# A change to a kernel

A Trainium2 kernel in raw Bass. Each change is traced through the code before it is run; then its result is given, and at the end why.

## The inputs

From the reference program:

~~~python
kernel_name = 'mk_rec_standalone_d1_rec_r8_ae1014'
_drawn_inputs = setup_inputs
def setup_inputs(seed: int=0):
    np.random.seed(seed)
    _w = jnp.asarray
    def _rec_inputs():
        import jax
        import jax.numpy as jnp
        _rk = jax.random.key(seed)
        r_x0 = -0.000520686 + 1.00062 * jax.random.normal(jax.random.fold_in(_rk, 1), (2048, 32, 32), jnp.float32)
        return r_x0
    r_x0 = _rec_inputs()
    def _L0_rec_setup():
        import jax, jax.numpy as jnp
        import numpy as np
        B, M, D = (256, 32, 32)
        H1, H2 = (128, 64)
        def _cin_layer(x0, x, kernel):
            m = x0.shape[1]
            h_prev = x.shape[1]
            W = kernel.reshape(m, h_prev, kernel.shape[1])
            return jnp.einsum('bmd,bhd,mho->bod', x0, x, W)
        key = jax.random.key(seed)
        ks = jax.random.split(key, 5)
        x0 = jax.random.normal(ks[0], (B, M, D), dtype=jnp.float32)
        k1 = jax.random.normal(ks[1], (M * M, M), dtype=jnp.float32) * 0.05
        k2 = jax.random.normal(ks[2], (M * M, H1), dtype=jnp.float32) * 0.05
        k3 = jax.random.normal(ks[3], (M * H1, H2), dtype=jnp.float32) * 0.05
        kf = jax.random.normal(ks[4], (M + H1 + H2, 1), dtype=jnp.float32) * 0.05
        return {'x0': x0, 'k1': k1, 'k2': k2, 'k3': k3, 'kf': kf}
    _L0_rec_all = _L0_rec_setup()
    _L0_rec_in = {k: v for k, v in _L0_rec_all.items() if k in ('k1', 'k2', 'k3', 'kf')}
    del _L0_rec_all
    return {'r_x0': r_x0, 'L0_rec_k1': _L0_rec_in['k1'], 'L0_rec_k2': _L0_rec_in['k2'], 'L0_rec_k3': _L0_rec_in['k3'], 'L0_rec_kf': _L0_rec_in['kf']}
def setup_inputs(seed=0):
    import zlib
    import numpy as np
    out = dict(_drawn_inputs(seed))
    spreads = {}
    factors = {}
    for name, (base, spread) in spreads.items():
        noise = np.random.default_rng([zlib.crc32(name.encode()), seed]).standard_normal(out[name].shape)
        drawn = base * np.exp(spread * noise) if base else spread * noise
        out[name] = jnp.asarray(drawn.astype(out[name].dtype))
    for name, factor in factors.items():
        out[name] = (out[name] * factor).astype(out[name].dtype)
    return out
~~~

## The kernel

This version passes the check below.

~~~python
from contextlib import ExitStack
import numpy as np
import concourse.bass as bass
from concourse import mybir
F32 = mybir.dt.float32
BF16 = mybir.dt.bfloat16
ALU = mybir.AluOpType
ACT = mybir.ActivationFunctionType
AX = mybir.AxisListType
B, M, D = 2048, 32, 32
H1, H2 = 128, 64
G = M
Q = 4
P = Q * M
CHUNK = 512
CHUNKS = 4
SLAB = CHUNKS * CHUNK
SLABS = B * D // SLAB
PAIR = SLAB // 2
BCH = CHUNK // D
WRAP = 2 * M
NBUF = 4
PARTS = 3
K3_PARTS = 2
ZERO, A, B_, C = (0, 0), (9, 2), (6, 6), (7, 8)
UV, UW, VW, WW = range(4)
TILES = 4
FIRST = {UV: (ZERO, A), UW: (ZERO, B_), VW: (A, C), WW: (B_, C)}
SECOND = {UW: (ZERO, C), VW: (A, B_)}
HALFWAY = slice((Q - 1) * M, P)
def index(pair, q, i):
    return tuple((i + first + step * q) % M for first, step in pair)
def rows_of_tables():
    orders = [[index(FIRST[t], q, i) for q in range(Q) for i in range(M)] for t in range(TILES)]
    rows = [[a * M + c for a, c in o] for o in orders] + [[c * M + a for a, c in o] for o in orders]
    return np.array(rows + [[(p % M) * (M + 1) for p in range(P)]])
def selections():
    pick = np.zeros((M, Q, M), np.float32)
    fold = np.zeros((Q, M, M), np.float32)
    home, fix = {}, np.zeros((P, 2, 2, P), np.float32)
    for q in range(Q):
        for i in range(M):
            for m in index((B_, C), q, i):
                pick[m, q, i] += 1
                fold[q, i, m] += 1
            for n, t in enumerate((UV, WW)):
                home[frozenset(index(FIRST[t], q, i))] = (n, q * M + i)
    for source, t in enumerate((UW, VW)):
        for q in range(Q):
            for i in range(M):
                n, row = home[frozenset(index(SECOND[t], q, i))]
                fix[q * M + i, n, source, row] += 1
    return (np.tile(pick.reshape(M, P), (CHUNKS, 1)),
            np.concatenate([fix.reshape(P, 4 * P), fold.reshape(P, M)], axis=1))
def last_of(kf3):
    kz = np.zeros((P, 3 * M), np.float32)
    kz[0:H2, M] = kz[H2:, M + 1] = kf3
    kz[:, 2 * M:] = np.tile(np.eye(M, dtype=np.float32), (Q, 1))
    return kz
def wait(engine, semaphore, value):
    if not isinstance(value, int) or value > 0:
        engine.wait_ge(semaphore, value)
def cin_kernel(nc, u_rows, v_rows, x_chunks, k1g, k2t, k3p, kz, kf, pick, fixes, out, t_tab):
    with ExitStack() as ctx:
        def sb(name, shape, dt=F32):
            return ctx.enter_context(nc.sbuf_tensor(name, shape, dt))
        def pb(name, shape):
            return ctx.enter_context(nc.psum_tensor(name, shape, F32))
        def sem(name):
            return ctx.enter_context(nc.semaphore(name))
        us = [sb(f"u_{n}", [P, SLAB]) for n in range(NBUF)]
        vs = [sb(f"v_{n}", [P, SLAB]) for n in range(NBUF)]
        xc = [sb(f"xc_{n}", [P, CHUNK]) for n in range(NBUF)]
        split = [sb(f"split_{p}", [P, PARTS, CHUNK], BF16) for p in range(2)]
        low = [sb(f"low_{p}", [P, CHUNK]) for p in range(2)]
        feat = [sb(f"feat_{p}", [P, SLAB]) for p in range(2)]
        prod = [sb(f"prod_{p}", [P, TILES, SLAB]) for p in range(2)]
        ysb = [sb(f"ysb_{p}", [P, CHUNK]) for p in range(2)]
        xy = [sb(f"xy_{p}", [P, CHUNK]) for p in range(2)]
        k3s = us[NBUF - 1][:].rearrange("p (k h) -> p k h", h=H1)
        k2s = vs[NBUF - 1][:, 0:M * G]
        kzs = sb("kzs", [P, 3 * M])
        vts = sb("vts", [P, H1])
        idle = sb("idle", [P, CHUNK], BF16)
        vk = sb("vk", [H1, M + 1])
        ts = sb("ts", [M + 1, M * G])
        k1s = sb("k1s", [P, 2 * TILES + 1, G])
        tl = sb("tl", [P, TILES, G])
        tr = sb("tr", [P, TILES, G])
        td = sb("td", [M, G])
        w = sb("w", [P, TILES, 2 * G])
        wf = sb("wf", [P, G])
        kf1 = sb("kf1", [P, 1])
        pick32 = sb("pick32", [P, P])
        picks = sb("picks", [P, P], BF16)
        fixs = sb("fixs", [P, 4 * P + M])
        ones = sb("ones", [P, CHUNKS])
        sums = sb("sums", [P, SLABS * BCH])
        result = sb("result", [CHUNKS, SLABS * BCH])
        acc = [[pb(f"acc_{p}_{h}", [P, CHUNK]) for h in range(2)] for p in range(2)]
        rot = pb("rot", [P, SLAB])
        vt_ps, v_ps = acc[0][1][:, 0:H1], acc[1][1][:, 0:M]
        t_ps = [acc[0][1][2 * M * n:2 * M * n + M + 1, :] for n in range(2)]
        fixes_ps = [acc[1][h][:, 0:2 * G].rearrange("p (n g) -> p n g", g=G) for h in range(2)]
        fold_ps = [acc[1][0][2 * M:3 * M, 2 * G:3 * G], acc[1][1][0:M, 2 * G:3 * G]]
        k2_in, kf2_in, kf1_in = (sem(n) for n in ("k2_in", "kf2_in", "kf1_in"))
        kz_in, k3_in = sem("kz_in"), [sem(f"k3_in{n}") for n in range(K3_PARTS)]
        pick_in, fix_in, k1_in = sem("pick_in"), sem("fix_in"), sem("k1_in")
        first_in = [sem(f"first_in{half}") for half in range(2)]
        uv_in = [sem(f"uv_in{n}") for n in range(NBUF)]
        xc_in = [sem(f"xc_in{n}") for n in range(NBUF)]
        feat_in = [sem(f"feat_in{p}") for p in range(2)]
        t_out, t_in, td_in, lin_in = (
            sem(n) for n in ("t_out", "t_in", "td_in", "lin_in"))
        stored = sem("stored")
        cleared, idle_ready, ones_ready = sem("cleared"), sem("idle_ready"), sem("ones_ready")
        vt_ready, vts_ready, v_done, v_ready = (sem(n) for n in ("vt_ready", "vts_ready", "v_done", "v_ready"))
        t_ready, ts_ready = sem("t_ready"), sem("ts_ready")
        w_ready = [sem(f"w_ready{h}") for h in range(2)]
        fix_ready = [sem(f"fix_ready{h}") for h in range(2)]
        fixed = [sem(f"fixed{h}") for h in range(2)]
        fold_ready = [sem(f"fold_ready{h}") for h in range(2)]
        wf_ready = [sem(f"wf_ready{h}") for h in range(2)]
        picks_ready = sem("picks_ready")
        high_ready, mid_ready = sem("high_ready"), sem("mid_ready")
        low_ready, split_ready = sem("low_ready"), sem("split_ready")
        first_split = sem("first_split")
        rot_ready = sem("rot_ready")
        uv_ready = sem("uv_ready")
        squares_ready = sem("squares_ready")
        products_ready = sem("products_ready")
        feat_ready = sem("feat_ready")
        acc_ready = sem("acc_ready")
        y_ready = sem("y_ready")
        xy_ready = sem("xy_ready")
        sums_ready = sem("sums_ready")
        logits_ready, result_ready = sem("logits_ready"), [sem(f"result_ready{n}") for n in range(2)]
        block = ctx.enter_context(nc.Block())
        def rows_of(x, s, rows, columns, first=0, width=None):
            return bass.AP(tensor=x.tensor, offset=s * (P * columns) + first,
                           ap=[[columns, rows], [1, width or columns]])
        def table(left, right, count=Q):
            (a, da), (c, dc) = left, right
            return bass.AP(tensor=t_tab.tensor, offset=(a * WRAP + c) * G,
                           ap=[[(da * WRAP + dc) * G, count], [(WRAP + 1) * G, M], [1, G]])
        def store_t(engine, copy):
            engine.dma_start(whole[copy * M:(copy + 1) * M, :].rearrange("p (copy n) -> p copy n", copy=2),
                             ts[0:M, :].rearrange("p (one n) -> p one n", one=1).to_broadcast([M, 2, M * G])
                             ).then_inc(t_out, 16)
        def pair(n):
            return slice(n * PAIR, (n + 1) * PAIR)
        def chunk(c):
            return slice(c * CHUNK, (c + 1) * CHUNK)
        def quad(c):
            return slice(c * M, (c + 1) * M)
        whole = t_tab.rearrange("p m g -> p (m g)")
        K3_COUNT = M // 2 // K3_PARTS
        LOGIT_PARTS = [(0, SLABS - 1), (SLABS - 1, SLABS)]
        @block.sync
        def _(sp):
            def load_xc(s, n):
                sp.dma_start(xc[n][:], rows_of(x_chunks, s, P, CHUNK)).then_inc(xc_in[n], 16)
            def load(s, n):
                sp.dma_start(us[n][:], rows_of(u_rows, s, P, SLAB)).then_inc(uv_in[n], 16)
                sp.dma_start(vs[n][:], rows_of(v_rows, s, P, SLAB)).then_inc(uv_in[n], 16)
            for n in range(K3_PARTS):
                ks = slice(n * K3_COUNT, (n + 1) * K3_COUNT)
                sp.dma_start(k3s[:, ks, :], k3p[:, ks, :]).then_inc(k3_in[n], 16)
            load_xc(0, 0)
            sp.dma_start(k2s, k2t).then_inc(k2_in, 16)
            load_xc(1, 1)
            sp.dma_start(k1s[:], k1g).then_inc(k1_in, 16)
            for half in (1, 0):
                for r, x in ((us, u_rows), (vs, v_rows)):
                    sp.dma_start(r[0][:, pair(half)], rows_of(x, 0, P, SLAB, half * PAIR, PAIR)
                                 ).then_inc(first_in[half], 16)
                if half == 1:
                    sp.dma_start(fixs[:], fixes).then_inc(fix_in, 16)
            load_xc(2, 2)
            load(1, 1)
            sp.wait_ge(t_out, 32)
            sp.dma_start(tl[:, UW, :], table(*FIRST[UW])).then_inc(t_in, 16)
            sp.dma_start(tr[:, UW, :], table(*FIRST[UW][::-1])).then_inc(t_in, 16)
            sp.dma_start(tl[:, WW, :], table(*FIRST[WW])).then_inc(t_in, 16)
            sp.dma_start(tr[:, WW, :], table(*FIRST[WW][::-1])).then_inc(t_in, 16)
            load(2, 2)
            load_xc(3, 3)
            load(3, 3)
            def fetch(s, n):
                if isinstance(s, int) and s < NBUF + 2:
                    sp.wait_ge(first_split, s - NBUF + 1)
                else:
                    sp.wait_ge(split_ready, s - NBUF - 1)
                load_xc(s, n)
                read = 4 * (s - NBUF + 1)
                sp.wait_ge(uv_ready, read)
                sp.wait_ge(products_ready, read)
                sp.wait_ge(feat_ready, s - NBUF + 1)
                load(s, n)
            for n in range(NBUF):
                fetch(NBUF + n, n)
            with sp.Fori(2, SLABS // NBUF) as it:
                for n in range(NBUF):
                    fetch(NBUF * it + n, n)
            for n, (s0, s1) in enumerate(LOGIT_PARTS):
                sp.wait_ge(result_ready[n], 1)
                sp.dma_start(bass.AP(tensor=out.tensor, offset=s0 * CHUNKS * BCH,
                                     ap=[[BCH, CHUNKS], [CHUNKS * BCH, s1 - s0], [1, BCH]]),
                             result[:, s0 * BCH:s1 * BCH].rearrange("c (s n) -> c s n", n=BCH)).then_inc(stored, 16)
            sp.wait_ge(stored, 32)
        @block.scalar
        def _(act):
            def square_w(s, p, n):
                nc.scalar.activation(prod[p][:, WW, pair(n)], rot[:, pair(n)], ACT.Square).then_inc(squares_ready, 1)
            def square_fields(s, p, n):
                wait(act, acc_ready, s - 1)
                nc.scalar.activation(feat[p][:], us[n][:], ACT.Square).then_inc(feat_ready, 1)
            def place_fields(s, p):
                fields = bass.AP(tensor=u_rows.tensor, offset=s * (P * SLAB), ap=[[SLAB, M], [1, SLAB]])
                act.wait_ge(feat_ready, s + 1)
                act.dma_start(feat[p][quad(1), :], fields).then_inc(feat_in[p], 16)
            def split_high(s, p, n):
                wait(act, rot_ready, s - 1)
                nc.scalar.activation(split[p][:, 0, :], xc[n][:], ACT.Copy).then_inc(high_ready, 1)
            def split_mid(s, p):
                act.wait_ge(low_ready, s + 1)
                nc.scalar.activation(split[p][:, 1, :], low[p][:], ACT.Copy).then_inc(mid_ready, 1)
            def take_y(s, p):
                act.wait_ge(acc_ready, s + 1)
                wait(act, xy_ready, s - 1)
                nc.scalar.activation(ysb[p][:], acc[p][1][:], ACT.Identity, bias=kf1[:]).then_inc(y_ready, 1)
            act.dma_start(kzs[:], kz).then_inc(kz_in, 16)
            act.dma_start(vk[:, M:M + 1], kf[M:M + H1, :]).then_inc(kf2_in, 16)
            act.dma_start(kf1[:], bass.AP(tensor=kf.tensor, offset=0, ap=[[0, CHUNKS], [1, M], [1, 1]])
                          ).then_inc(kf1_in, 16)
            act.dma_start(pick32[:], pick).then_inc(pick_in, 16)
            act.wait_ge(xc_in[0], 16)
            split_high(0, 0, 0)
            act.wait_ge(xc_in[1], 16)
            split_high(1, 1, 1)
            split_mid(0, 0)
            act.wait_ge(t_ready, 1)
            nc.scalar.copy(ts[:, CHUNK:], t_ps[1]).then_inc(ts_ready, 1)
            act.wait_ge(ts_ready, 2)
            store_t(act, 0)
            store_t(act, 1)
            split_mid(1, 1)
            act.wait_ge(rot_ready, 1)
            square_w(0, 0, 0)
            act.wait_ge(products_ready, 2)
            square_w(0, 0, 1)
            act.wait_ge(xc_in[2], 16)
            split_high(2, 0, 2)
            act.wait_ge(t_out, 32)
            act.dma_start(tl[:, VW, :], table(*FIRST[VW])).then_inc(t_in, 16)
            act.wait_ge(cleared, 2)
            act.dma_start(tr[0:HALFWAY.start, VW, :], table(*FIRST[VW][::-1], count=Q - 1)).then_inc(t_in, 16)
            act.dma_start(tl[:, UV, :], table(*FIRST[UV])).then_inc(t_in, 16)
            act.dma_start(tr[:, UV, :], table(*FIRST[UV][::-1])).then_inc(t_in, 16)
            act.wait_ge(cleared, 1)
            act.dma_start(wf[quad(1), :], ts[M:M + 1, :]).then_inc(lin_in, 16)
            for half in range(2):
                act.wait_ge(first_in[half], 32)
            split_mid(2, 0)
            square_fields(0, 0, 0)
            place_fields(0, 0)
            act.wait_ge(kf1_in, 16)
            def step(it, n):
                s = NBUF * it + n
                p, q = n % 2, (n + 1) % 2
                if not isinstance(s, int) or s >= 1:
                    take_y(s - 1, q)
                if not isinstance(s, int) or s + 1 < SLABS:
                    act.wait_ge(rot_ready, s + 2)
                    wait(act, acc_ready, s)
                    square_w(s + 1, q, 0)
                    m, turn = (n + 1) % NBUF, it + (n + 1) // NBUF
                    wait(act, uv_in[m], 32 * turn + (32 if m else 0))
                    if not isinstance(s, int) or 1 <= s < SLABS - 2:
                        after = (n + 2) % NBUF
                        act.wait_ge(xc_in[after], 16 * (it + (n + 2) // NBUF + 1))
                        split_high(s + 2, p, after)
                    square_fields(s + 1, q, m)
                    act.wait_ge(products_ready, 4 * (s + 1) + 2)
                    square_w(s + 1, q, 1)
                    place_fields(s + 1, q)
                    if not isinstance(s, int) or 1 <= s < SLABS - 2:
                        split_mid(s + 2, p)
            for n in range(NBUF):
                step(0, n)
            with act.Fori(1, SLABS // NBUF - 1) as it:
                for n in range(NBUF):
                    step(it, n)
            for n in range(NBUF):
                step(SLABS // NBUF - 1, n)
            take_y(SLABS - 1, (SLABS - 1) % 2)
            s0, s1 = LOGIT_PARTS[0]
            act.wait_ge(logits_ready, 1)
            nc.scalar.copy(result[:, s0 * BCH:s1 * BCH], rot[0:CHUNKS, s0 * BCH:s1 * BCH]).then_inc(result_ready[0], 1)
        @block.gpsimd
        def _(pool):
            def multiply_uv(p, n, half):
                nc.gpsimd.tensor_tensor(prod[p][:, UV, pair(half)], us[n][:, pair(half)], vs[n][:, pair(half)],
                                        ALU.mult).then_inc(uv_ready, 2)
            def split_rest(s, p, n):
                pool.wait_ge(high_ready, s + 1)
                nc.gpsimd.tensor_tensor(low[p][:], xc[n][:], split[p][:, 0, :], ALU.subtract).then_inc(low_ready, 1)
                pool.wait_ge(mid_ready, s + 1)
                nc.gpsimd.tensor_tensor(split[p][:, 2, :], low[p][:], split[p][:, 1, :], ALU.subtract
                                        ).then_inc(split_ready, 1)
            def add_tables(h, left, right):
                nc.gpsimd.tensor_tensor(w[:, :, h * G:(h + 1) * G], left, right, ALU.add).then_inc(w_ready[h], 1)
            pool.wait_ge(k1_in, 16)
            add_tables(0, k1s[:, 0:TILES, :], k1s[:, TILES:2 * TILES, :])
            pool.wait_ge(first_in[1], 32)
            multiply_uv(0, 0, 1)
            pool.wait_ge(first_in[0], 32)
            multiply_uv(0, 0, 0)
            pool.wait_ge(t_out, 32)
            pool.dma_start(td[:], bass.AP(tensor=t_tab.tensor, offset=0,
                                          ap=[[(WRAP + 1) * G, M], [1, G]])).then_inc(td_in, 16)
            split_rest(2, 0, 2)
            pool.wait_ge(t_in, 16 * 8)
            add_tables(1, tl[:], tr[:])
            def step(it, n):
                s = NBUF * it + n
                if isinstance(s, int) and s + 1 == SLABS:
                    return
                m, turn = (n + 1) % NBUF, it + (n + 1) // NBUF
                wait(pool, uv_in[m], 32 * turn + (32 if m else 0))
                wait(pool, acc_ready, s)
                for half in range(2):
                    multiply_uv((n + 1) % 2, m, half)
                if not isinstance(s, int) or 1 <= s < SLABS - 2:
                    split_rest(s + 2, n % 2, (n + 2) % NBUF)
            for n in range(NBUF):
                step(0, n)
            with pool.Fori(1, SLABS // NBUF - 1) as it:
                for n in range(NBUF):
                    step(it, n)
            for n in range(NBUF):
                step(SLABS // NBUF - 1, n)
        @block.vector
        def _(dve):
            nc.vector.memset(idle[:], 0.0).then_inc(idle_ready, 1)
            nc.vector.memset(wf[:], 0.0).then_inc(cleared, 1)
            nc.vector.memset(tr[HALFWAY, VW, :], 0.0).then_inc(cleared, 1)
            nc.vector.memset(ones[:], 0.0).then_inc(ones_ready, 1)
            dve.wait_ge(ones_ready, 1)
            for c in range(CHUNKS):
                nc.vector.memset(ones[quad(c), c:c + 1], 1.0).then_inc(ones_ready, 1)
            dve.wait_ge(vt_ready, 1)
            nc.vector.tensor_copy(vts[:], vt_ps).then_inc(vts_ready, 1)
            dve.wait_ge(v_done, 1)
            nc.vector.tensor_copy(vk[:, 0:M], v_ps).then_inc(v_ready, 1)
            def split_low(s):
                dve.wait_ge(high_ready, s + 1)
                nc.vector.tensor_tensor(low[s][:], xc[s][:], split[s][:, 0, :], ALU.subtract).then_inc(low_ready, 1)
            def split_last(s):
                dve.wait_ge(mid_ready, s + 1)
                nc.vector.tensor_tensor(split[s][:, 2, :], low[s][:], split[s][:, 1, :], ALU.subtract
                                        ).then_inc(first_split, 1)
            def columns(h):
                return slice(h * G, (h + 1) * G)
            def subtract_fixes(h):
                dve.wait_ge(fix_ready[h], 2)
                for n, t in enumerate((UV, WW)):
                    nc.vector.tensor_tensor(w[:, t, columns(h)], w[:, t, columns(h)], fixes_ps[h][:, n, :],
                                            ALU.subtract).then_inc(fixed[h], 1)
                dve.wait_ge(fixed[h], 2)
                nc.vector.tensor_scalar(w[:, WW, columns(h)], w[:, WW, columns(h)], 0.5, None, ALU.mult
                                        ).then_inc(fixed[h], 1)
            def fold_squares(h, rows, given):
                dve.wait_ge(fold_ready[h], 1)
                nc.vector.tensor_tensor(wf[rows, :], given, fold_ps[h], ALU.subtract).then_inc(wf_ready[h], 1)
            def multiply_w(s, p, n, halves=(1, 0)):
                for half in halves:
                    if isinstance(s, int) and s == 0:
                        dve.wait_ge(first_in[half], 32)
                    if half == 0:
                        dve.wait_ge(squares_ready, 2 * s + 1)
                    for t, r in ((UW, us), (VW, vs)):
                        nc.vector.tensor_tensor(prod[p][:, t, pair(half)], rot[:, pair(half)], r[n][:, pair(half)],
                                                ALU.mult).then_inc(products_ready, 1)
            def multiply_xy(s, p):
                dve.wait_ge(y_ready, s + 1)
                wait(dve, sums_ready, s - 1)
                nc.vector.tensor_tensor(xy[p][:], acc[p][0][:], ysb[p][:], ALU.mult).then_inc(xy_ready, 1)
                dve.wait_ge(xy_ready, s + 1)
                nc.vector.tensor_reduce(sums[:, bass.ds(s * BCH, BCH)], xy[p][:].rearrange("p (b d) -> p b d", d=D),
                                        AX.X, ALU.add).then_inc(sums_ready, 1)
            dve.wait_ge(pick_in, 16)
            nc.vector.tensor_copy(picks[:], pick32[:]).then_inc(picks_ready, 1)
            split_low(0)
            dve.wait_ge(t_ready, 1)
            nc.vector.tensor_copy(ts[:, 0:CHUNK], t_ps[0]).then_inc(ts_ready, 1)
            split_last(0)
            split_low(1)
            dve.wait_ge(rot_ready, 1)
            multiply_w(0, 0, 0, (1,))
            subtract_fixes(0)
            fold_squares(0, quad(2), k1s[quad(2), 2 * TILES, :])
            multiply_w(0, 0, 0, (0,))
            split_last(1)
            dve.wait_ge(rot_ready, 2)
            dve.wait_ge(uv_in[1], 32)
            multiply_w(1, 1, 1, (1,))
            subtract_fixes(1)
            dve.wait_ge(td_in, 16)
            fold_squares(1, quad(0), td[:])
            multiply_w(1, 1, 1, (0,))
            def step(it, n):
                s = NBUF * it + n
                p, q = n % 2, (n + 1) % 2
                if not isinstance(s, int) or s >= 1:
                    multiply_xy(s - 1, q)
                if not isinstance(s, int) or 1 <= s < SLABS - 1:
                    dve.wait_ge(rot_ready, s + 2)
                    m, turn = (n + 1) % NBUF, it + (n + 1) // NBUF
                    wait(dve, uv_in[m], 32 * turn + (32 if m else 0))
                    multiply_w(s + 1, q, m)
            for n in range(NBUF):
                step(0, n)
            with dve.Fori(1, SLABS // NBUF - 1) as it:
                for n in range(NBUF):
                    step(it, n)
            for n in range(NBUF):
                step(SLABS // NBUF - 1, n)
            multiply_xy(SLABS - 1, (SLABS - 1) % 2)
            s0, s1 = LOGIT_PARTS[1]
            dve.wait_ge(logits_ready, 2)
            nc.vector.tensor_copy(result[:, s0 * BCH:s1 * BCH], rot[0:CHUNKS, CHUNK:CHUNK + (s1 - s0) * BCH]
                                  ).then_inc(result_ready[1], 1)
        @block.tensor
        def _(pe):
            def rotate(p):
                for part in range(PARTS):
                    for c in range(CHUNKS):
                        mm = nc.tensor.matmul(rot[:, chunk(c)], picks[quad(c), :], split[p][quad(c), part, :],
                                              start=(part == 0), stop=(part == PARTS - 1))
                mm.then_inc(rot_ready, 1)
            def contract(s, h, p, tiles, first, count=None):
                for t in tiles:
                    if t == UV:
                        pe.wait_ge(uv_ready, 4 * s + 4)
                    elif t == WW:
                        pe.wait_ge(squares_ready, 2 * s + 2)
                    else:
                        pe.wait_ge(products_ready, 4 * s + (3 if t == UW else 4))
                    if h == 1 and t == VW and count is not None:
                        pe.wait_ge(feat_ready, s + 1)
                        pe.wait_ge(feat_in[p], count)
                    for c in range(CHUNKS):
                        nc.tensor.matmul(acc[p][h][quad(c), :], w[:, t, h * G:(h + 1) * G], prod[p][:, t, chunk(c)],
                                         start=(t == first), stop=False, skip_group_check=True)
            def features(p):
                for h, rows in ((0, slice(2 * M, 4 * M)), (1, slice(0, 2 * M))):
                    for c in range(CHUNKS):
                        mm = nc.tensor.matmul(acc[p][h][quad(c), :], wf[rows, :], feat[p][rows, chunk(c)], start=False,
                                              stop=True, skip_group_check=True)
                mm.then_inc(acc_ready, 1)
            def fixes_of(h):
                for n in range(2):
                    for source, t in enumerate((UW, VW)):
                        at = (2 * n + source) * P
                        mm = nc.tensor.matmul(fixes_ps[h][:, n, :], fixs[:, at:at + P], w[:, t, h * G:(h + 1) * G],
                                              start=(source == 0), stop=(source == 1))
                    mm.then_inc(fix_ready[h], 1)
            def fold(h):
                pe.wait_ge(fixed[h], 3)
                nc.tensor.matmul(fold_ps[h], fixs[:, 4 * P:], w[:, WW, h * G:(h + 1) * G], start=True, stop=True
                                 ).then_inc(fold_ready[h], 1)
            def logits(n):
                s0, s1 = LOGIT_PARTS[n]
                nc.tensor.matmul(rot[0:CHUNKS, n * CHUNK:n * CHUNK + (s1 - s0) * BCH], ones[:],
                                 sums[:, s0 * BCH:s1 * BCH], start=True, stop=True).then_inc(logits_ready, 1)
            def keep_clock_up(bank, times):
                with pe.Fori(0, times):
                    for _ in range(4):
                        nc.tensor.matmul(bank[:], idle[:, 0:P], idle[:], start=True, stop=True)
            pe.wait_ge(idle_ready, 1)
            keep_clock_up(acc[0][0], 2)
            pe.wait_ge(kz_in, 16)
            for n in range(K3_PARTS):
                pe.wait_ge(k3_in[n], 16)
                for j in range(K3_COUNT):
                    k = n * K3_COUNT + j
                    mm = nc.tensor.matmul(vt_ps[quad(k % Q), :], kzs[:, M - 2 * k:2 * M - 2 * k], k3s[:, k, :],
                                          start=(k < Q), stop=(k >= M // 2 - Q), skip_group_check=True)
                if n == 0:
                    keep_clock_up(acc[0][0], 1)
            mm.then_inc(vt_ready, 1)
            pe.wait_ge(vts_ready, 1)
            nc.tensor.matmul(v_ps, vts[:], kzs[:, 2 * M:], start=True, stop=True).then_inc(v_done, 1)
            pe.wait_ge(v_ready, 1)
            pe.wait_ge(kf2_in, 16)
            pe.wait_ge(k2_in, 16)
            for n in range(2):
                mm = nc.tensor.matmul(t_ps[n], vk[:], k2s[:, n * CHUNK:(n + 1) * CHUNK], start=True, stop=True)
            mm.then_inc(t_ready, 1)
            pe.wait_ge(picks_ready, 1)
            pe.wait_ge(first_split, 1)
            rotate(0)
            pe.wait_ge(w_ready[0], 1)
            pe.wait_ge(fix_in, 16)
            fixes_of(0)
            pe.wait_ge(ts_ready, 2)
            keep_clock_up(acc[0][1], 2)
            fold(0)
            contract(0, 0, 0, (WW, UV), WW)
            pe.wait_ge(first_split, 2)
            pe.wait_ge(products_ready, 4)
            rotate(1)
            contract(0, 0, 0, (UW, VW), WW)
            pe.wait_ge(w_ready[1], 1)
            fixes_of(1)
            contract(0, 1, 0, (UW, VW), UW)
            fold(1)
            contract(0, 1, 0, (UV, WW), UW)
            pe.wait_ge(feat_ready, 1)
            pe.wait_ge(feat_in[0], 16)
            for h in range(2):
                pe.wait_ge(wf_ready[h], 1)
            pe.wait_ge(lin_in, 16)
            features(0)
            def step(it, n):
                s = NBUF * it + n
                p = n % 2
                if not isinstance(s, int) or s + 1 < SLABS:
                    pe.wait_ge(split_ready, s)
                    pe.wait_ge(products_ready, 4 * s + 4)
                    pe.wait_ge(squares_ready, 2 * s + 2)
                    rotate((n + 1) % 2)
                wait(pe, xy_ready, s - 1)
                for h in range(2):
                    contract(s, h, p, (UV, WW, UW, VW), UV, 32 * it + 16 * (n // 2 + 1))
                features(p)
            for n in range(1, NBUF):
                step(0, n)
            with pe.Fori(1, SLABS // NBUF - 1) as it:
                for n in range(NBUF):
                    step(it, n)
            for n in range(NBUF):
                step(SLABS // NBUF - 1, n)
            pe.wait_ge(ones_ready, 1 + CHUNKS)
            pe.wait_ge(sums_ready, SLABS - 1)
            logits(0)
            pe.wait_ge(sums_ready, SLABS)
            logits(1)
def kernel(r_x0, L0_rec_k1, L0_rec_k2, L0_rec_k3, L0_rec_kf):
    import concourse.bacc as bacc
    from concourse.bass_utils import run_bass_kernel_spmd
    x = np.asarray(r_x0).transpose(1, 0, 2).reshape(M, SLABS, SLAB).transpose(1, 0, 2)
    pick, fixes = selections()
    k1g = np.asarray(L0_rec_k1)[rows_of_tables()]
    k1g[TILES + VW, HALFWAY] = 0
    def shifted(shift):
        first, step = shift
        return np.ascontiguousarray(x[:, [(i + first + step * q) % M for q in range(Q) for i in range(M)]])
    arrays = {
        "u_rows": shifted(ZERO),
        "v_rows": shifted(A),
        "x_chunks": np.ascontiguousarray(x.reshape(SLABS, M, CHUNKS, CHUNK).transpose(0, 2, 1, 3)),
        "k1g": np.ascontiguousarray(k1g.transpose(1, 0, 2)),
        "k2t": np.ascontiguousarray(np.asarray(L0_rec_k2).T),
        "k3p": np.ascontiguousarray(np.asarray(L0_rec_k3).reshape(M // 2, 2, H1, H2).transpose(1, 3, 0, 2)
                                    ).reshape(P, M // 2, H1),
        "kz": last_of(np.asarray(L0_rec_kf)[M + H1:, 0]),
        "kf": np.ascontiguousarray(L0_rec_kf),
        "pick": pick,
        "fixes": fixes,
    }
    nc = bacc.Bacc("TRN2", target_bir_lowering=False, num_devices=1)
    ins = [nc.dram_tensor(n, a.shape, mybir.dt.from_np(a.dtype), kind="ExternalInput").ap()
           for n, a in arrays.items()]
    out = nc.dram_tensor("logit", (B, 1), F32, kind="ExternalOutput").ap()
    t_tab = nc.dram_tensor("t_tab", (WRAP, WRAP, G), F32, kind="Internal").ap()
    cin_kernel(nc, *ins, out, t_tab)
    return run_bass_kernel_spmd(nc, [arrays], core_ids=[0]).results[0]["logit"]
~~~

## The check

Each version is built for the chip and then run in the instruction-level simulator with its race detector on. The run must end, and the outputs must be finite and agree with the reference within bounds. A version can fail by a data race, a semaphore race, a deadlock, NaN or inf, wrong values, a read of memory that it has not written, or a refusal by the build. The simulator fills memory that was never written with NaN and refuses most reads of bytes that still belong to an earlier tile.

## Change 1, to the kernel above

~~~diff
--- before.py
+++ after.py
@@ -28,6 +28,7 @@
 FIRST = {UV: (ZERO, A), UW: (ZERO, B_), VW: (A, C), WW: (B_, C)}
 SECOND = {UW: (ZERO, C), VW: (A, B_)}
 HALFWAY = slice((Q - 1) * M, P)
+YS = slice(2 * M, P)
 def index(pair, q, i):
     return tuple((i + first + step * q) % M for first, step in pair)
 def rows_of_tables():
@@ -75,7 +76,7 @@
         low = [sb(f"low_{p}", [P, CHUNK]) for p in range(2)]
         feat = [sb(f"feat_{p}", [P, SLAB]) for p in range(2)]
         prod = [sb(f"prod_{p}", [P, TILES, SLAB]) for p in range(2)]
-        ysb = [sb(f"ysb_{p}", [P, CHUNK]) for p in range(2)]
+        x1sb = [sb(f"x1sb_{p}", [P, CHUNK]) for p in range(2)]
         xy = [sb(f"xy_{p}", [P, CHUNK]) for p in range(2)]
         k3s = us[NBUF - 1][:].rearrange("p (k h) -> p k h", h=H1)
         k2s = vs[NBUF - 1][:, 0:M * G]
@@ -87,9 +88,10 @@
         k1s = sb("k1s", [P, 2 * TILES + 1, G])
         tl = sb("tl", [P, TILES, G])
         tr = sb("tr", [P, TILES, G])
-        td = sb("td", [M, G])
+        td = sb("td", [P, G])
         w = sb("w", [P, TILES, 2 * G])
         wf = sb("wf", [P, G])
+        wl = sb("wl", [P, G])
         kf1 = sb("kf1", [P, 1])
         pick32 = sb("pick32", [P, P])
         picks = sb("picks", [P, P], BF16)
@@ -102,14 +104,13 @@
         vt_ps, v_ps = acc[0][1][:, 0:H1], acc[1][1][:, 0:M]
         t_ps = [acc[0][1][2 * M * n:2 * M * n + M + 1, :] for n in range(2)]
         fixes_ps = [acc[1][h][:, 0:2 * G].rearrange("p (n g) -> p n g", g=G) for h in range(2)]
-        fold_ps = [acc[1][0][2 * M:3 * M, 2 * G:3 * G], acc[1][1][0:M, 2 * G:3 * G]]
+        fold_ps = [acc[1][0][0:M, 2 * G:3 * G], acc[1][1][2 * M:, 2 * G:3 * G]]
         k2_in, kf2_in, kf1_in = (sem(n) for n in ("k2_in", "kf2_in", "kf1_in"))
         kz_in, k3_in = sem("kz_in"), [sem(f"k3_in{n}") for n in range(K3_PARTS)]
         pick_in, fix_in, k1_in = sem("pick_in"), sem("fix_in"), sem("k1_in")
         first_in = [sem(f"first_in{half}") for half in range(2)]
         uv_in = [sem(f"uv_in{n}") for n in range(NBUF)]
         xc_in = [sem(f"xc_in{n}") for n in range(NBUF)]
-        feat_in = [sem(f"feat_in{p}") for p in range(2)]
         t_out, t_in, td_in, lin_in = (
             sem(n) for n in ("t_out", "t_in", "td_in", "lin_in"))
         stored = sem("stored")
@@ -131,7 +132,8 @@
         products_ready = sem("products_ready")
         feat_ready = sem("feat_ready")
         acc_ready = sem("acc_ready")
-        y_ready = sem("y_ready")
+        x1_done = sem("x1_done")
+        x1_ready = sem("x1_ready")
         xy_ready = sem("xy_ready")
         sums_ready = sem("sums_ready")
         logits_ready, result_ready = sem("logits_ready"), [sem(f"result_ready{n}") for n in range(2)]
@@ -187,21 +189,19 @@
             load_xc(3, 3)
             load(3, 3)
             def fetch(s, n):
-                if isinstance(s, int) and s < NBUF + 2:
-                    sp.wait_ge(first_split, s - NBUF + 1)
-                else:
-                    sp.wait_ge(split_ready, s - NBUF - 1)
-                load_xc(s, n)
-                read = 4 * (s - NBUF + 1)
-                sp.wait_ge(uv_ready, read)
-                sp.wait_ge(products_ready, read)
-                sp.wait_ge(feat_ready, s - NBUF + 1)
+                sp.wait_ge(acc_ready, s - NBUF + 1)
                 load(s, n)
+                if not isinstance(s, int) or s + 1 < SLABS:
+                    load_xc(s + 1, (n + 1) % NBUF)
+            sp.wait_ge(first_split, 1)
+            load_xc(NBUF, 0)
             for n in range(NBUF):
                 fetch(NBUF + n, n)
-            with sp.Fori(2, SLABS // NBUF) as it:
+            with sp.Fori(2, SLABS // NBUF - 1) as it:
                 for n in range(NBUF):
                     fetch(NBUF * it + n, n)
+            for n in range(NBUF):
+                fetch(SLABS - NBUF + n, n)
             for n, (s0, s1) in enumerate(LOGIT_PARTS):
                 sp.wait_ge(result_ready[n], 1)
                 sp.dma_start(bass.AP(tensor=out.tensor, offset=s0 * CHUNKS * BCH,
@@ -215,20 +215,16 @@
             def square_fields(s, p, n):
                 wait(act, acc_ready, s - 1)
                 nc.scalar.activation(feat[p][:], us[n][:], ACT.Square).then_inc(feat_ready, 1)
-            def place_fields(s, p):
-                fields = bass.AP(tensor=u_rows.tensor, offset=s * (P * SLAB), ap=[[SLAB, M], [1, SLAB]])
-                act.wait_ge(feat_ready, s + 1)
-                act.dma_start(feat[p][quad(1), :], fields).then_inc(feat_in[p], 16)
             def split_high(s, p, n):
                 wait(act, rot_ready, s - 1)
                 nc.scalar.activation(split[p][:, 0, :], xc[n][:], ACT.Copy).then_inc(high_ready, 1)
             def split_mid(s, p):
                 act.wait_ge(low_ready, s + 1)
                 nc.scalar.activation(split[p][:, 1, :], low[p][:], ACT.Copy).then_inc(mid_ready, 1)
-            def take_y(s, p):
-                act.wait_ge(acc_ready, s + 1)
+            def take_x1(s, p):
+                act.wait_ge(x1_done, s + 1)
                 wait(act, xy_ready, s - 1)
-                nc.scalar.activation(ysb[p][:], acc[p][1][:], ACT.Identity, bias=kf1[:]).then_inc(y_ready, 1)
+                nc.scalar.copy(x1sb[p][:], acc[p][0][:]).then_inc(x1_ready, 1)
             act.dma_start(kzs[:], kz).then_inc(kz_in, 16)
             act.dma_start(vk[:, M:M + 1], kf[M:M + H1, :]).then_inc(kf2_in, 16)
             act.dma_start(kf1[:], bass.AP(tensor=kf.tensor, offset=0, ap=[[0, CHUNKS], [1, M], [1, 1]])
@@ -253,23 +249,21 @@
             split_high(2, 0, 2)
             act.wait_ge(t_out, 32)
             act.dma_start(tl[:, VW, :], table(*FIRST[VW])).then_inc(t_in, 16)
-            act.wait_ge(cleared, 2)
+            act.wait_ge(cleared, 1)
             act.dma_start(tr[0:HALFWAY.start, VW, :], table(*FIRST[VW][::-1], count=Q - 1)).then_inc(t_in, 16)
             act.dma_start(tl[:, UV, :], table(*FIRST[UV])).then_inc(t_in, 16)
             act.dma_start(tr[:, UV, :], table(*FIRST[UV][::-1])).then_inc(t_in, 16)
-            act.wait_ge(cleared, 1)
-            act.dma_start(wf[quad(1), :], ts[M:M + 1, :]).then_inc(lin_in, 16)
+            for group in (2, 3):
+                act.dma_start(wl[quad(group), :], ts[M:M + 1, :]).then_inc(lin_in, 16)
             for half in range(2):
                 act.wait_ge(first_in[half], 32)
             split_mid(2, 0)
             square_fields(0, 0, 0)
-            place_fields(0, 0)
-            act.wait_ge(kf1_in, 16)
             def step(it, n):
                 s = NBUF * it + n
                 p, q = n % 2, (n + 1) % 2
                 if not isinstance(s, int) or s >= 1:
-                    take_y(s - 1, q)
+                    take_x1(s - 1, q)
                 if not isinstance(s, int) or s + 1 < SLABS:
                     act.wait_ge(rot_ready, s + 2)
                     wait(act, acc_ready, s)
@@ -283,7 +277,6 @@
                     square_fields(s + 1, q, m)
                     act.wait_ge(products_ready, 4 * (s + 1) + 2)
                     square_w(s + 1, q, 1)
-                    place_fields(s + 1, q)
                     if not isinstance(s, int) or 1 <= s < SLABS - 2:
                         split_mid(s + 2, p)
             for n in range(NBUF):
@@ -293,7 +286,7 @@
                     step(it, n)
             for n in range(NBUF):
                 step(SLABS // NBUF - 1, n)
-            take_y(SLABS - 1, (SLABS - 1) % 2)
+            take_x1(SLABS - 1, (SLABS - 1) % 2)
             s0, s1 = LOGIT_PARTS[0]
             act.wait_ge(logits_ready, 1)
             nc.scalar.copy(result[:, s0 * BCH:s1 * BCH], rot[0:CHUNKS, s0 * BCH:s1 * BCH]).then_inc(result_ready[0], 1)
@@ -317,8 +310,8 @@
             pool.wait_ge(first_in[0], 32)
             multiply_uv(0, 0, 0)
             pool.wait_ge(t_out, 32)
-            pool.dma_start(td[:], bass.AP(tensor=t_tab.tensor, offset=0,
-                                          ap=[[(WRAP + 1) * G, M], [1, G]])).then_inc(td_in, 16)
+            pool.dma_start(td[YS, :], bass.AP(tensor=t_tab.tensor, offset=0,
+                                          ap=[[0, 2], [(WRAP + 1) * G, M], [1, G]])).then_inc(td_in, 16)
             split_rest(2, 0, 2)
             pool.wait_ge(t_in, 16 * 8)
             add_tables(1, tl[:], tr[:])
@@ -343,7 +336,6 @@
         @block.vector
         def _(dve):
             nc.vector.memset(idle[:], 0.0).then_inc(idle_ready, 1)
-            nc.vector.memset(wf[:], 0.0).then_inc(cleared, 1)
             nc.vector.memset(tr[HALFWAY, VW, :], 0.0).then_inc(cleared, 1)
             nc.vector.memset(ones[:], 0.0).then_inc(ones_ready, 1)
             dve.wait_ge(ones_ready, 1)
@@ -383,9 +375,11 @@
                         nc.vector.tensor_tensor(prod[p][:, t, pair(half)], rot[:, pair(half)], r[n][:, pair(half)],
                                                 ALU.mult).then_inc(products_ready, 1)
             def multiply_xy(s, p):
-                dve.wait_ge(y_ready, s + 1)
+                dve.wait_ge(x1_ready, s + 1)
+                dve.wait_ge(acc_ready, s + 1)
                 wait(dve, sums_ready, s - 1)
-                nc.vector.tensor_tensor(xy[p][:], acc[p][0][:], ysb[p][:], ALU.mult).then_inc(xy_ready, 1)
+                nc.vector.scalar_tensor_tensor(xy[p][:], acc[p][1][:], kf1[:], x1sb[p][:], ALU.add, ALU.mult
+                                               ).then_inc(xy_ready, 1)
                 dve.wait_ge(xy_ready, s + 1)
                 nc.vector.tensor_reduce(sums[:, bass.ds(s * BCH, BCH)], xy[p][:].rearrange("p (b d) -> p b d", d=D),
                                         AX.X, ALU.add).then_inc(sums_ready, 1)
@@ -399,7 +393,7 @@
             dve.wait_ge(rot_ready, 1)
             multiply_w(0, 0, 0, (1,))
             subtract_fixes(0)
-            fold_squares(0, quad(2), k1s[quad(2), 2 * TILES, :])
+            fold_squares(0, quad(0), k1s[quad(0), 2 * TILES, :])
             multiply_w(0, 0, 0, (0,))
             split_last(1)
             dve.wait_ge(rot_ready, 2)
@@ -407,8 +401,9 @@
             multiply_w(1, 1, 1, (1,))
             subtract_fixes(1)
             dve.wait_ge(td_in, 16)
-            fold_squares(1, quad(0), td[:])
+            fold_squares(1, YS, td[YS, :])
             multiply_w(1, 1, 1, (0,))
+            dve.wait_ge(kf1_in, 16)
             def step(it, n):
                 s = NBUF * it + n
                 p, q = n % 2, (n + 1) % 2
@@ -439,7 +434,7 @@
                         mm = nc.tensor.matmul(rot[:, chunk(c)], picks[quad(c), :], split[p][quad(c), part, :],
                                               start=(part == 0), stop=(part == PARTS - 1))
                 mm.then_inc(rot_ready, 1)
-            def contract(s, h, p, tiles, first, count=None):
+            def contract(s, h, p, tiles, first):
                 for t in tiles:
                     if t == UV:
                         pe.wait_ge(uv_ready, 4 * s + 4)
@@ -447,18 +442,23 @@
                         pe.wait_ge(squares_ready, 2 * s + 2)
                     else:
                         pe.wait_ge(products_ready, 4 * s + (3 if t == UW else 4))
-                    if h == 1 and t == VW and count is not None:
-                        pe.wait_ge(feat_ready, s + 1)
-                        pe.wait_ge(feat_in[p], count)
                     for c in range(CHUNKS):
-                        nc.tensor.matmul(acc[p][h][quad(c), :], w[:, t, h * G:(h + 1) * G], prod[p][:, t, chunk(c)],
-                                         start=(t == first), stop=False, skip_group_check=True)
-            def features(p):
-                for h, rows in ((0, slice(2 * M, 4 * M)), (1, slice(0, 2 * M))):
-                    for c in range(CHUNKS):
-                        mm = nc.tensor.matmul(acc[p][h][quad(c), :], wf[rows, :], feat[p][rows, chunk(c)], start=False,
-                                              stop=True, skip_group_check=True)
-                mm.then_inc(acc_ready, 1)
+                        mm = nc.tensor.matmul(acc[p][h][quad(c), :], w[:, t, h * G:(h + 1) * G], prod[p][:, t, chunk(c)],
+                                              start=(t == first), stop=(first is None and t == tiles[-1]),
+                                              skip_group_check=True)
+                return mm
+            def feature(h, p, group, weights, source, opens, closes):
+                for c in range(CHUNKS):
+                    mm = nc.tensor.matmul(acc[p][h][quad(c), :], weights[quad(group), :], source[quad(group), chunk(c)],
+                                          start=opens, stop=closes, skip_group_check=True)
+                return mm
+            def features(p, n):
+                feature(0, p, 0, wf, feat[p], False, True).then_inc(x1_done, 1)
+                feature(1, p, 2, wf, feat[p], False, False)
+                feature(1, 1 - p, 3, wl, us[n + 1], True, False)
+                feature(0, 1 - p, 0, wf, feat[1 - p], True, False)
+                feature(1, p, 2, wl, us[n], False, True).then_inc(acc_ready, 1)
+                feature(1, 1 - p, 3, wf, feat[1 - p], False, False)
             def fixes_of(h):
                 for n in range(2):
                     for source, t in enumerate((UW, VW)):
@@ -468,8 +468,10 @@
                     mm.then_inc(fix_ready[h], 1)
             def fold(h):
                 pe.wait_ge(fixed[h], 3)
-                nc.tensor.matmul(fold_ps[h], fixs[:, 4 * P:], w[:, WW, h * G:(h + 1) * G], start=True, stop=True
-                                 ).then_inc(fold_ready[h], 1)
+                for n in range(h + 1):
+                    mm = nc.tensor.matmul(fold_ps[h][quad(n), :], fixs[:, 4 * P:], w[:, WW, h * G:(h + 1) * G],
+                                          start=True, stop=True)
+                mm.then_inc(fold_ready[h], 1)
             def logits(n):
                 s0, s1 = LOGIT_PARTS[n]
                 nc.tensor.matmul(rot[0:CHUNKS, n * CHUNK:n * CHUNK + (s1 - s0) * BCH], ones[:],
@@ -517,12 +519,11 @@
             contract(0, 1, 0, (UW, VW), UW)
             fold(1)
             contract(0, 1, 0, (UV, WW), UW)
-            pe.wait_ge(feat_ready, 1)
-            pe.wait_ge(feat_in[0], 16)
             for h in range(2):
                 pe.wait_ge(wf_ready[h], 1)
-            pe.wait_ge(lin_in, 16)
-            features(0)
+            pe.wait_ge(lin_in, 32)
+            pe.wait_ge(feat_ready, 2)
+            features(0, 0)
             def step(it, n):
                 s = NBUF * it + n
                 p = n % 2
@@ -532,9 +533,17 @@
                     pe.wait_ge(squares_ready, 2 * s + 2)
                     rotate((n + 1) % 2)
                 wait(pe, xy_ready, s - 1)
-                for h in range(2):
-                    contract(s, h, p, (UV, WW, UW, VW), UV, 32 * it + 16 * (n // 2 + 1))
-                features(p)
+                tiles = (UV, WW, UW, VW)
+                if n % 2 == 1:
+                    contract(s, 0, p, tiles, None).then_inc(x1_done, 1)
+                    contract(s, 1, p, tiles, None).then_inc(acc_ready, 1)
+                    return
+                contract(s, 0, p, tiles, UV)
+                contract(s, 1, p, tiles[:-1], UV)
+                pe.wait_ge(feat_ready, s + 2)
+                pe.wait_ge(xy_ready, s)
+                contract(s, 1, p, tiles[-1:], UV)
+                features(p, n)
             for n in range(1, NBUF):
                 step(0, n)
             with pe.Fori(1, SLABS // NBUF - 1) as it:
~~~

### Trace

1. Hunks in order.
- `YS` = partitions 64..127.
- `ysb` becomes `x1sb`, same shape.
- `td` grows to 128 partitions; new `wl` [128, 32].
- `fold_ps[0]` moves to `acc[1][0]` partitions 0..31, `fold_ps[1]` to `acc[1][1]` partitions 64..127, columns 64..95.
- `feat_in` removed; `y_ready` replaced by `x1_done`, `x1_ready`.
- SP `fetch` waits only on `acc_ready`; `xc` is loaded one slab ahead; the last trip is peeled.
- ACT: `place_fields` removed; `take_x1` copies `acc[p][0]`; `cleared` wait 1; two DMAs into `wl`; `kf1_in` wait removed.
- Pool: `td[YS]` broadcast load.
- DVE: `wf` memset removed; `scalar_tensor_tensor` on `acc[p][1]`; new fold rows; `kf1_in` wait added.
- PE: `contract` flags; `feature`/`features` open the next slab's banks; `fold` loops; prologue waits; odd and even steps.

2. Constants: SLABS = 65536/2048 = 32, `first_split` reaches 2, `split_ready` = k once slab k+1 is split. `acc[p][h]` is one bank each, `rot` four banks.

3. SP, `load(s, n)`. For s=4, `acc_ready` ≥ 1 comes from `feature(1, p, 2, wl, us[n], ...)`, the PE read of `us[0]`. Pool, DVE and ACT reads of `us[0]`/`vs[0]` precede it through `uv_ready` 4, `products_ready` 4, `feat_ready` 2. For s=5, `us[1]` is read by PE in `features(0, 0)`, before step 1's `acc_ready` = 2. The Trainium skill, "TensorE: Matmul & The Clock Gate", states that matmuls start and end in program order, so the later increment covers that read.

4. SP, `load_xc`. `load_xc(4, 0)` waits `first_split` 1, which follows `split_low(0)` and `split_mid(0)`. `fetch(4)` loads `xc[1]` after `acc_ready` 1; PE waited `first_split` 2 before `rotate(1)`. `fetch(5)` loads `xc[2]` after `acc_ready` 2; step 1 waited `split_ready` 1. Generally `fetch(s)` overwrites slab s-3's `xc`, and PE step s-4 waited `split_ready` s-4. `fetch(31)` skips the load; the `Fori(2, 7)` maximum is slab 28. `xc_in[0]` goes 16, then 32 for slab 4, matching ACT's `16 * (it + (n + 2) // NBUF + 1)` at s=2. Could two loads be in flight on `xc_in[0]`? The second waits `first_split`, which follows ACT's wait for 16. Can the later fetch stall a loop? Slab 5's `xc` needs `acc_ready` 1 and is wanted at ACT step 3, so no cycle forms.

5. `cleared` now has one increment, the `tr` memset; the wait of 1 matches. `wf` is read on quads 0, 2, 3, written by `fold_squares(0, quad(0))` and `fold_squares(1, YS)`, behind `wf_ready`. `wl` quads 2, 3 are written by two DMAs; `lin_in` 32 is the full count. `ts` row 32 was covered by `ts_ready` 2. `td[YS]` takes 2×32 rows behind `td_in`. `k1s[quad(0), 8]` holds rows `(p % M) * (M + 1)`, equal in every quad. `kf1` is waited for on DVE before the first `multiply_xy`.

6. Operands. `scalar_tensor_tensor` has one PSUM tensor, with `kf1` and `x1sb` in SBUF at partition 0. In `fold_squares(1)`, `td[YS]`, `fold_ps[1]` and `wf[YS]` all start at 64. `fold_ps[1][quad(1)]` starts at 96, a column tile position that `acc[..][quad(3)]` also uses and that is among 0/32/64/96. `weights` and `source` share `quad(group)`.

7. Row tiles in `features`. Consecutive features use row group and bank: (0, acc[p][0]), (2, acc[p][1]), (3, acc[q][1]), (0, acc[q][0]), (2, acc[p][1]), (3, acc[q][1]). Each bank sees a single 32-row group, so no two different row tiles of one mode meet in a bank.

8. Prologue `features(0, 0)` writes `acc[1][0]`, `acc[1][1]`. Earlier readers are the copy of `v_ps`, `subtract_fixes` and `fold_squares`; both `wf_ready` waits follow them. `feat_ready` 2 comes from ACT step 0's `square_fields(1, 1, 1)`, which needs `rot_ready` 2 and `uv_in[1]` 32, neither depending on `features`; that wait also orders PE's read of `us[1]` after its load.

9. Accumulation. `start=True` opens `acc[1][1]` and `acc[1][0]` per quadrant, c = 0..3; later matmuls add. Slab 1's y gets `wl`·`us[1]` quad 3 and `wf`·`feat[1]` quad 3. ZERO has step 0, so every quad of `u_rows` holds the plain fields. Odd steps use `first=None`, so `start` is false throughout and `stop` falls on VW.

10. PSUM readers, steps 0 and 1. ACT step 1: `take_x1(0, 0)` waits `x1_done` 1, reads `acc[0][0]`, which PE no longer writes until step 2's `wait(pe, xy_ready, 1)`. DVE reads `acc[0][1]` after `acc_ready` 1; the feature after that increment writes `acc[1][1]`, another bank. `x1sb[p]` is rewritten after `xy_ready` s-1. Step 1's `x1_done` 2 ends the writes of `acc[1][0]`, `acc_ready` 2 those of `acc[1][1]`. Step 2's features overwrite both after `xy_ready` 2, which follows `x1_ready` 2. Both counters rise once per slab, to 32.

11. Is `feat[q]` rewritten while PE still reads it? The last feature of even step s reads `feat[1-p]` (slab s+1) after `acc_ready` s+1. ACT next writes that buffer for slab s+3 at step s+2, after `acc_ready` s+2 from PE step s+1, later in matmul order. `feat[p]` for slab s+2 is written at ACT step s+1 after `acc_ready` s+1, which follows both reads of `feat[p]`.

12. New waits at PE step 2: `feat_ready` 4 and `xy_ready` 2, then a cycle test. `feat_ready` 4 is `square_fields(3)` in ACT step 2. Before it: `take_x1(1)` needs `x1_done` 2 (step 1); `rot_ready` 4, issued at the start of PE step 2; `acc_ready` 2; `uv_in[3]`; `split_high(4)` needs `xc_in[0]` 32 and `rot_ready` 3. `xy_ready` 2 is DVE step 2's `multiply_xy(1)`, needing `x1_ready` 2, `acc_ready` 2; DVE step 1's `multiply_w(2)` needs `squares_ready` 5 from ACT step 1. All come without step 2's features.

13. Middle, s=14 (it=3, n=2): `feat_ready` 16 needs `us[3]` slab 15, fetched after `acc_ready` 12; `xc` slab 16 also comes with `fetch(15)`. ACT's `take_x1(14)` in step 15 waits `x1_done` 15 from PE step 14, after which PE step 15's rotate waits `split_ready` 15, from Pool's `split_rest(16)` behind ACT step 14's `split_mid(16)`; no loop. Last, s=30: `feat_ready` 32 from ACT step 30, `us[3]` is slab 31; step 31 is odd and closes. `n + 1` ≤ 3 for even n.

14. `load(3, 3)` overwrites `k3s`/`k2s` after `t_out` 32, unchanged. `us[n + 1]` reloading for slab s+5 waits `acc_ready` s+2, later than its read. Space grows by 128 bytes per partition for `wl`.

15. No race, cycle or unwritten read follows from the lines traced. The riskiest new access is `features` opening `acc[1-p]` while slab s-1's readers could still hold it, closed by `pe.wait_ge(xy_ready, s)`. Residual risk lies in the handling of groups left open across steps and of mixed tile sizes in one bank; the Trainium skill does not say how those are checked. The version is expected to pass.

Verdict before the run: it passes the check (chance of passing: 77 in 100).

### Result

The version passed the check. It also gave the right result on a Trainium2 chip.

## Why change 1 passed

A near version failed with a data race:

~~~text
PsumBankConflict: PSUM bank conflict (core 0): PE WRITE(acc_0_1) and the earlier PE WRITE(acc_0_1) both use PSUM bank 1, partitions 0-31, and nothing orders them: the earlier instruction is PE instruction #110 and engine PE is only synchronized with PE instructions through #97. PSUM collision: two Tensor Engine matmuls from different row tiles (stationary operands at SBUF partitions 32 and 64, tiling mode 32x32) write the same PSUM bank quadrant (partitions 0-31 and 0-31) without ordering. The PE array runs different row tiles of one tiling mode concurrently; on trn2 this is NRT error 1004 (PSUM_COLLISION) at 4 or more fp32 columns per matmul and silently wrong sums at 1-2 columns.
[cut]
~~~

From that version to this one (the hunks that bear on the fault; one other is left out):

~~~diff
--- before.py
+++ after.py
@@ -29,4 +29,5 @@
 SECOND = {UW: (ZERO, C), VW: (A, B_)}
 HALFWAY = slice((Q - 1) * M, P)
+YS = slice(2 * M, P)
 def index(pair, q, i):
     return tuple((i + first + step * q) % M for first, step in pair)
@@ -91,4 +92,5 @@
         w = sb("w", [P, TILES, 2 * G])
         wf = sb("wf", [P, G])
+        wl = sb("wl", [P, G])
         kf1 = sb("kf1", [P, 1])
         pick32 = sb("pick32", [P, P])
@@ -103,5 +105,5 @@
         t_ps = [acc[0][1][2 * M * n:2 * M * n + M + 1, :] for n in range(2)]
         fixes_ps = [acc[1][h][:, 0:2 * G].rearrange("p (n g) -> p n g", g=G) for h in range(2)]
-        fold_ps = [acc[1][0][0:M, 2 * G:3 * G], acc[1][1][M:2 * M, 2 * G:3 * G]]
+        fold_ps = [acc[1][0][0:M, 2 * G:3 * G], acc[1][1][2 * M:, 2 * G:3 * G]]
         k2_in, kf2_in, kf1_in = (sem(n) for n in ("k2_in", "kf2_in", "kf1_in"))
         kz_in, k3_in = sem("kz_in"), [sem(f"k3_in{n}") for n in range(K3_PARTS)]
@@ -248,10 +250,10 @@
             act.wait_ge(t_out, 32)
             act.dma_start(tl[:, VW, :], table(*FIRST[VW])).then_inc(t_in, 16)
-            act.wait_ge(cleared, 2)
+            act.wait_ge(cleared, 1)
             act.dma_start(tr[0:HALFWAY.start, VW, :], table(*FIRST[VW][::-1], count=Q - 1)).then_inc(t_in, 16)
             act.dma_start(tl[:, UV, :], table(*FIRST[UV])).then_inc(t_in, 16)
             act.dma_start(tr[:, UV, :], table(*FIRST[UV][::-1])).then_inc(t_in, 16)
-            act.wait_ge(cleared, 1)
-            act.dma_start(wf[quad(2), :], ts[M:M + 1, :]).then_inc(lin_in, 16)
+            for group in (2, 3):
+                act.dma_start(wl[quad(group), :], ts[M:M + 1, :]).then_inc(lin_in, 16)
             for half in range(2):
                 act.wait_ge(first_in[half], 32)
@@ -309,6 +311,6 @@
             multiply_uv(0, 0, 0)
             pool.wait_ge(t_out, 32)
-            pool.dma_start(td[quad(1), :], bass.AP(tensor=t_tab.tensor, offset=0,
-                                          ap=[[(WRAP + 1) * G, M], [1, G]])).then_inc(td_in, 16)
+            pool.dma_start(td[YS, :], bass.AP(tensor=t_tab.tensor, offset=0,
+                                          ap=[[0, 2], [(WRAP + 1) * G, M], [1, G]])).then_inc(td_in, 16)
             split_rest(2, 0, 2)
             pool.wait_ge(t_in, 16 * 8)
@@ -401,5 +402,5 @@
             subtract_fixes(1)
             dve.wait_ge(td_in, 16)
-            fold_squares(1, quad(1), td[quad(1), :])
+            fold_squares(1, YS, td[YS, :])
             multiply_w(1, 1, 1, (0,))
             dve.wait_ge(kf1_in, 16)
@@ -447,16 +448,16 @@
                                               skip_group_check=True)
                 return mm
-            def feature(h, p, group, source, opens, closes):
+            def feature(h, p, group, weights, source, opens, closes):
                 for c in range(CHUNKS):
-                    mm = nc.tensor.matmul(acc[p][h][quad(c), :], wf[quad(group), :], source[quad(group), chunk(c)],
+                    mm = nc.tensor.matmul(acc[p][h][quad(c), :], weights[quad(group), :], source[quad(group), chunk(c)],
                                           start=opens, stop=closes, skip_group_check=True)
                 return mm
             def features(p, n):
-                feature(0, p, 0, feat[p], False, True).then_inc(x1_done, 1)
-                feature(1, p, 1, feat[p], False, False)
-                feature(1, 1 - p, 2, us[n + 1], True, False)
-                feature(1, p, 2, us[n], False, True).then_inc(acc_ready, 1)
-                feature(0, 1 - p, 0, feat[1 - p], True, False)
-                feature(1, 1 - p, 1, feat[1 - p], False, False)
+                feature(0, p, 0, wf, feat[p], False, True).then_inc(x1_done, 1)
+                feature(1, p, 2, wf, feat[p], False, False)
+                feature(1, 1 - p, 3, wl, us[n + 1], True, False)
+                feature(0, 1 - p, 0, wf, feat[1 - p], True, False)
+                feature(1, p, 2, wl, us[n], False, True).then_inc(acc_ready, 1)
+                feature(1, 1 - p, 3, wf, feat[1 - p], False, False)
             def fixes_of(h):
                 for n in range(2):
@@ -468,6 +469,8 @@
             def fold(h):
                 pe.wait_ge(fixed[h], 3)
-                nc.tensor.matmul(fold_ps[h], fixs[:, 4 * P:], w[:, WW, h * G:(h + 1) * G], start=True, stop=True
-                                 ).then_inc(fold_ready[h], 1)
+                for n in range(h + 1):
+                    mm = nc.tensor.matmul(fold_ps[h][quad(n), :], fixs[:, 4 * P:], w[:, WW, h * G:(h + 1) * G],
+                                          start=True, stop=True)
+                mm.then_inc(fold_ready[h], 1)
             def logits(n):
                 s0, s1 = LOGIT_PARTS[n]
@@ -519,5 +522,5 @@
             for h in range(2):
                 pe.wait_ge(wf_ready[h], 1)
-            pe.wait_ge(lin_in, 16)
+            pe.wait_ge(lin_in, 32)
             pe.wait_ge(feat_ready, 2)
             features(0, 0)
~~~

The weakest place is `features`, where 32-row matmuls follow one another into the `acc` banks with no semaphore between them. The deciding rule comes from the Trainium skill, "PSUM — Partial Sum Buffer", and the message repeats it: matmuls from different row tiles of one tiling mode must not write one bank × quadrant at the same time, and software has to keep them apart.

In the near version `feature(1, p, 1, feat[p], False, False)` and `feature(1, p, 2, us[n], False, True)` both wrote `acc[p][1]`, with stationary operands at `wf[quad(1)]` (partition 32) and `wf[quad(2)]` (partition 64). The message names `acc_0_1` and these two partitions. These two calls are the only 32×32 matmuls into that bank. Counting the matmuls in the order they run, #97 is `fold(1)`, covered by the `wf_ready` waits, and #110 is the first matmul of `feature(1, p, 1, feat[p], False, False)` in `features(0, 0)`. `acc[1 - p][1]` also took groups 2 and 1; no printed message covers that pair.

In this version both writes to `acc[p][1]` use group 2, both writes to `acc[1 - p][1]` use group 3, and both `acc[..][0]` banks use group 0. Two weight sets cannot share one quad of `wf`, so the linear weights sit in `wl` quads 2 and 3 behind `pe.wait_ge(lin_in, 32)`. The squares' weights are written twice through `td[YS, :]`, the `fold` loop and `fold_squares(1, YS, td[YS, :])`. The original kernel's `features` had one 64-row tile per bank.

The trace in hindsight. Step 7 decided it: it listed the row group and bank of all six `feature` calls and found a single 32-row group per bank, the property that the near version lacked. Step 15 ranked the reopening of `acc[1-p]` as the riskiest access; `pe.wait_ge(xy_ready, s)` does close it, but the near failure lay in the row tiles of step 7. The doubts of step 15, groups left open across steps and mixed tile sizes in one bank, are settled for this kernel by the pass and by the right result on the chip. No step rested on left-out lines.

To carry over. When a change splits a contraction into 32-row matmuls that accumulate into shared PSUM banks, list for each bank the start partition of every stationary operand. Two different row groups of one tiling mode in one bank × quadrant need a wait or an explicit drain between them, or the weights placed again so that the bank sees one group.
